# A change to a kernel

A Trainium2 kernel in raw Bass for eight cores. Each change is traced through the code before it is run; then its result is given, and at the end why.

## The inputs

From the reference program:

~~~python
kernel_name = 'mk_macaron_d1_jaxref_1024_c74e7c'
~~~

The reference program's inputs, by name, type and shape, before any split over the cores:

~~~text
L0_attn_x: float32 [8, 4096, 1024]
L0_attn_w: float32 [1024]
L0_attn_u: float32 [1024]
L0_attn_mix_k: float32 [1024]
L0_attn_mix_v: float32 [1024]
L0_attn_mix_r: float32 [1024]
L0_attn_Wk: float32 [1024, 1024]
L0_attn_Wv: float32 [1024, 1024]
L0_attn_Wr: float32 [1024, 1024]
L0_attn_Wo: float32 [1024, 1024]
L0_ffn_w_gate: float32 [4096, 1024]
L0_ffn_w_up: float32 [4096, 1024]
L0_ffn_w_down: float32 [1024, 4096]
~~~

## The kernel

This version passes the check below. Parts that the changes do not touch are left out, as marked.

~~~python
import contextlib
import numpy as np
import concourse.bass as bass
import concourse.mybir as mybir
from concourse.bass_utils import run_bass_kernel_spmd
F32 = mybir.dt.float32
BF16 = mybir.dt.bfloat16
F16 = mybir.dt.float16
F8 = mybir.dt.float8e4
ALU = mybir.AluOpType
ACT = mybir.ActivationFunctionType
AXX = mybir.AxisListType.X
P = 128
NEG = -1.0e30
RMAGIC = 12582912.0
HMAGIC = 1536.0
def _flat(t):
    return int(np.prod(t.shape[1:]))
def ap2(t, off, n, pcnt=P):
    return bass.AP(t, off, [[_flat(t), pcnt], [1, n]])
def ap3(t, off, d1, s1, d2, s2=1, pcnt=P):
    return bass.AP(t, off, [[_flat(t), pcnt], [s1, d1], [s2, d2]])
class Sig:
    def __init__(self, nc, ctx, name, table):
        self.sem = ctx.enter_context(nc.semaphore(name))
# ... lines 26 to 28 left out
    def tick(self, key=None, by=1):
        self.n += by
        if key is not None:
            self.at[key] = self.n
        return self.sem
    def val(self, key):
        return self.at[key] if self.whole else self.at.get(key, 1)
def build_pass(table, T, C, II):
    NCT = C // P
    TT = 512
    NSUB = TT // P
    NT = T // TT
    IW = 512
    NIW = II // IW
    NIC = II // P
    NST = NIW * NSUB
    ND = 8
    NJ = NIC // ND
    NW = 11
    NFIRST = 3
    UB = 4096
    XW = TT + 16
    KD = 4
    NSLOT = NCT + 2
    SLOT_FIRST = {0: 0, 1: 2, 2: 5, 3: 8, 4: 11, 5: 14, 6: 17, 7: 20, 8: 23, 9: 26}
    SLOT_LATER = {4: 0, 5: 5, 6: 10, 7: 15, 8: 20, 9: 24}
    nc = bass.Bass("TRN2", target_bir_lowering=False, dynamic_dma_scratch_size=1024)
    x_in = nc.dram_tensor("x", [T, C], F32, kind="ExternalInput").ap()
    out = nc.dram_tensor("out", [T, C], F32, kind="ExternalOutput").ap()
    wf_in = nc.dram_tensor("Wffn", [24, P, UB], F32, kind="ExternalInput").ap()
    wa_in = nc.dram_tensor("Watt", [16, P, UB // 2], F32, kind="ExternalInput").ap()
    prm_d = nc.dram_tensor("prm", [P, 5 * NCT], F32, kind="ExternalInput").ap()
    scr_f = nc.dram_tensor("scr_f", [24, P, UB], F8, kind="Internal").ap()
    scr_a = nc.dram_tensor("scr_a", [16, P, UB // 2], BF16, kind="Internal").ap()
    scr_x1 = nc.dram_tensor("scr_x1", [T, C], F32, kind="Internal").ap()
    scr_x2 = nc.dram_tensor("scr_x2", [T, C], F32, kind="Internal").ap()
    ctx = contextlib.ExitStack()
    with ctx:
        def sbt(name, shape, dt=F32):
            return ctx.enter_context(nc.sbuf_tensor(name, shape, dt))
        def sig(name):
            return Sig(nc, ctx, name, table)
        dv = sig("dve_done")
        ac = sig("act_done")
# ... lines 73 to 75 left out
        ch_in = [sig(f"chunk_landed{i}") for i in range(8)]
        q8_st = [sig(f"ternary_stored{i}") for i in range(2)]
        at_in = [sig(f"attn_chunk_landed{i}") for i in range(2)]
        at_st = [sig(f"attn_chunk_stored{i}") for i in range(2)]
        w_in = [sig(f"unit_landed{i}") for i in range(NW)]
        x_ld = sig("x_landed")
        x_st = sig("x_stored")
        xqT_in = [sig(f"xqT_landed{i}") for i in range(NSUB)]
        hqT_in = [sig(f"hqT_landed{i}") for i in range(NSUB)]
        xnT_in = [sig(f"xnT_landed{i}") for i in range(NSUB)]
        psA = ctx.enter_context(nc.psum_tensor("psA", [P, 8, 512], F32))
        def psum(bank, n, pcnt=P):
            return ap2(psA, bank * 512, n, pcnt)
# ... lines 89 to 93 left out
        ones = sbt("ones", [P, P])
        mhalf = sbt("mhalf", [P, NSUB])
        red = sbt("red", [P, 24])
        acc = sbt("acc", [P, 3])
        wmean = sbt("wmean", [P, 3])
        winv = sbt("winv", [P, 3])
        wk127 = sbt("wk127", [P, 3])
        magic = sbt("magic", [P, 1])
# ... lines 102 to 107 left out
        amax = sbt("amax", [P, NSUB])
        ainv = sbt("ainv", [P, NSUB])
        qs = sbt("qs", [P, NSUB])
        gsc = [sbt(f"gsc{f}", [P, NSUB]) for f in range(2)]
        usc = [sbt(f"usc{f}", [P, NSUB]) for f in range(2)]
        dsc = [sbt(f"dsc{f}", [P, NSUB]) for f in range(2)]
        hm = sbt("hm", [P, NSUB, NIW // 2 + 1])
        ha = sbt("ha", [P, NSUB])
        wkd = sbt("wkd", [P, 1])
        hs = sbt("hs", [P, NSUB])
        xs = sbt("xs", [P, NSUB, C])
        xqT = sbt("xqT", [P, NCT, TT], F16)
        sctx = contextlib.ExitStack()
        def sb0(name, shape, dt=F32):
            return sctx.enter_context(nc.sbuf_tensor(name, shape, dt))
        atf = [sb0(f"atf{i}", [P, UB // 2]) for i in range(2)]
        atb = [sb0(f"atb{i}", [P, UB // 2], BF16) for i in range(2)]
        sctx.close()
        kvr_sb = [sbt(nm, [P, NCT, TT], F16) for nm in ("k_sb", "v_sb", "sr_sb")]
        k_sb, v_sb, sr_sb = kvr_sb
        sctx = contextlib.ExitStack()
        wch = [sb0(f"wch{i}", [P, UB]) for i in range(8)]
        junk = sb0("junk", [P, UB], F16)
        qf = [sb0(f"qf{i}", [P, UB], F16) for i in range(2)]
        q8 = [sb0(f"q8{i}", [P, UB], F8) for i in range(2)]
        sctx.close()
        sctx = contextlib.ExitStack()
        ring = [sb0(f"ring{i}", [P, UB // 2], BF16) for i in range(NW)]
        ring8 = [r.bitcast(F8) for r in ring]
        hbuf = sb0("hbuf", [P, NSUB, II], F16)
        hqT = sb0("hqT", [P, NIC, TT], F16)
        gate = [sb0(f"gate{i}", [P, IW]) for i in range(4)]
        xnT = sb0("xnT", [P, NCT, XW], BF16)
        lrp = [sb0(f"lrp{i}", [P, NCT, TT], BF16) for i in range(2)]
        rwk = lrp[1]
        wctx = contextlib.ExitStack()
        def sb1(name, shape, dt=F32):
            return wctx.enter_context(nc.sbuf_tensor(name, shape, dt))
        ob = sb1("ob", [P, TT + 1])
        pb = sb1("pb", [P, TT + 1])
        qb = sb1("qb", [P, TT + 1])
# ... lines 149 to 153 left out
        wctx = contextlib.ExitStack()
        cen = [sb1(f"cen{i}", [P, C]) for i in range(NSUB)]
        xq = [sb1(f"xq{i}", [P, C], F16) for i in range(NSUB)]
# ... lines 157 to 159 left out
        units = []
# ... lines 161 to 171 left out
            if r >= 1:
                units += [("dn1", r - 1, k) for k in range(ND)]
        unit_no = {u: n for n, u in enumerate(units)}
        def unit_src(ph, k):
            if ph in ("gu0", "gu1"):
                return scr_f[(k % 2) * 8 + k // 2, :, :]
            if ph in ("dn0", "dn1"):
                return scr_f[16 + k, :, :]
            if ph == "kvr":
                return scr_a[k, :, :]
            return scr_a[12 + k, :, :]
        def x_rows(t, i):
            return bass.AP(t.tensor, i * TT * C, [[C, P], [P * C, NSUB], [1, C]])
        def sync_prog(e):
            e.dma_start(prm[:], prm_d[:, :]).then_inc(prm_in.tick("all", 16), 16)
            e.dma_start(xs[:], x_rows(x_in, 0)).then_inc(x_ld.tick(("lnx", 0), 16), 16)
            def chunk(m):
                e.dma_start(wch[m % 8][:], wf_in[m, :, :]).then_inc(ch_in[m % 8].tick(m, 16), 16)
            for m in range(8):
                chunk(m)
            for m in range(24):
                if m + 8 < 24:
                    e.wait_ge(dv.sem, dv.val(("t1", m)))
                    chunk(m + 8)
                e.wait_ge(dv.sem, dv.val(("tern", m)))
                e.dma_start(scr_f[m, :, :], q8[m % 2][:]).then_inc(q8_st[m % 2].tick(m, 16), 16)
            for i in range(2):
                e.wait_ge(q8_st[i].sem, q8_st[i].n)
            def cast_load(a):
                if a >= 2:
                    e.wait_ge(po.sem, po.val(("cast", a - 2)))
                e.dma_start(atf[a % 2][:], wa_in[a, :, :]).then_inc(at_in[a % 2].tick(a, 16), 16)
            def cast_store(a):
                e.wait_ge(po.sem, po.val(("cast", a)))
                e.dma_start(scr_a[a, :, :], atb[a % 2][:]).then_inc(at_st[a % 2].tick(a, 16), 16)
            def turn_xq(f, t):
                for sub in range(NSUB):
                    e.wait_ge(dv.sem, dv.val(("xq", f, t, sub)))
                    e.dma_start_transpose(ap3(xqT, sub * P, NCT, TT, P), xq[sub][:]
                                          ).then_inc(xqT_in[sub].tick((f, t), 16), 16)
            def turn_xn(t):
                for sub in range(NSUB):
                    e.wait_ge(dv.sem, dv.val(("xn", t, sub)))
                    e.dma_start_transpose(ap3(xnT, 16 + sub * P, NCT, XW, P), xn[sub][:]
                                          ).then_inc(xnT_in[sub].tick(t, 16), 16)
            def turn_hq(f, t, sub):
                e.wait_ge(dv.sem, dv.val(("hq", f, t, sub)))
                e.dma_start_transpose(ap3(hqT, sub * P, NIC, TT, P), ap2(hbuf, sub * II, II)
                                      ).then_inc(hqT_in[sub].tick((f, t), 16), 16)
            def after(ph, t, k):
                if ph in ("gu0", "gu1"):
                    f = int(ph == "gu1")
                    if k == 2 * NIW - 3:
                        turn_hq(f, t, 0)
# ... lines 226 to 231 left out
                    turn_xq(1, t - 1)
                if ph == "wo" and t == NT - 1 and k == 3:
                    turn_xq(1, t)
                if ph == "dn0" and t == 0 and k == ND - 1:
                    turn_xn(0)
                if ph == "gu1" and t + 1 < NT and k == 3:
                    turn_xn(t + 1)
                if ph == "kvr" and t + 1 < NT and k == 11:
                    turn_xq(0, t + 1)
                if ph == "gu0" and t == 0:
                    if k == 0:
                        cast_load(0)
                        cast_load(1)
                    cast_store(k)
                    if k + 2 < 16:
                        cast_load(k + 2)
                if ph == "gu0" and k == 1 and t >= 2:
                    e.wait_ge(dv.sem, dv.val(("dev", 1, t - 2, NSUB - 1)))
                    e.dma_start(x_rows(out, t - 2), xs[:]).then_inc(x_st.tick(("out", t - 2), 16), 16)
                if ph == "gu0" and k == 6 and t >= 1:
                    if t >= 2:
                        e.wait_ge(x_st.sem, x_st.val(("out", t - 2)))
                    else:
                        e.wait_ge(dv.sem, dv.val(("xread", 0, t)))
# ... lines 256 to 260 left out
                    e.wait_ge(dv.sem, dv.val(("xread", 1, t - 1)))
# ... lines 262 to 271 left out
                if ph == "dn1" and t < NT - 1 and k == 1:
                    if t + 2 < NT:
                        e.wait_ge(dv.sem, dv.val(("xread", 0, t + 2)))
# ... lines 275 to 277 left out
                    e.wait_ge(x_st.sem, x_st.val(("x2", t)))
                    e.dma_start(xs[:], x_rows(scr_x2, t)).then_inc(x_ld.tick(("d2", t), 16), 16)
                if ph == "dn1" and t == NT - 2 and k == ND - 1:
                    e.wait_ge(dv.sem, dv.val(("dev", 1, t, NSUB - 1)))
                    e.dma_start(x_rows(out, t), xs[:]).then_inc(x_st.tick(("out", t), 16), 16)
                    e.wait_ge(x_st.sem, x_st.val(("out", t)))
                    e.dma_start(xs[:], x_rows(scr_x1, t + 1)).then_inc(x_ld.tick(("wo", t + 1), 16), 16)
            e.wait_ge(dv.sem, dv.val("prep"))
            turn_xq(0, 0)
            for n, (ph, t, k) in enumerate(units):
                if n >= NW:
                    e.wait_ge(pe.sem, pe.val(("unit", n - NW)))
                    after(*units[n - NW])
                if ph in ("kvr", "wo") and t == 0:
                    a = k + (12 if ph == "wo" else 0)
                    e.wait_ge(at_st[a % 2].sem, at_st[a % 2].val(a))
                dst = ring[n % NW] if ph in ("kvr", "wo") else ring8[n % NW]
                e.dma_start(dst[:], unit_src(ph, k)).then_inc(w_in[n % NW].tick(n, 16), 16)
            for n in range(len(units) - NW, len(units)):
                e.wait_ge(pe.sem, pe.val(("unit", n)))
                after(*units[n])
            e.wait_ge(dv.sem, dv.val(("dev", 1, NT - 1, NSUB - 1)))
            e.dma_start(x_rows(out, NT - 1), xs[:]).then_inc(x_st.tick(("out", NT - 1), 16), 16)
            e.wait_ge(x_st.sem, x_st.val(("out", NT - 1)))
        def gpsimd_prog(e):
            def own():
                e.wait_ge(po.sem, po.n)
            e.memset(mhalf[:], -0.5).then_inc(po.tick(), 1)
            def root(key):
                e.wait_ge(dv.sem, dv.val(("var", key)))
                var = ap3(mv, 1, NSUB, 2, 1)
                e.tensor_scalar(ve[:], var, 1.0e-5, None, ALU.add).then_inc(po.tick(), 1)
                own()
                e.tensor_tensor(ry[:], ve[:], mhalf[:], ALU.pow).then_inc(po.tick(), 1)
                own()
                e.tensor_tensor(rt[:], ry[:], ry[:], ALU.mult).then_inc(po.tick(), 1)
                own()
                e.tensor_tensor(rt[:], rt[:], ve[:], ALU.mult).then_inc(po.tick(), 1)
                own()
                e.tensor_scalar(rt[:], rt[:], -0.5, 1.5, ALU.mult, ALU.add).then_inc(po.tick(), 1)
                own()
                e.tensor_tensor(rstd[:], ry[:], rt[:], ALU.mult).then_inc(po.tick(("rstd", key)), 1)
            root(("q", 0, 0))
            for a in range(16):
                e.wait_ge(at_in[a % 2].sem, at_in[a % 2].val(a))
                if a >= 2:
                    e.wait_ge(at_st[a % 2].sem, at_st[a % 2].val(a - 2))
                e.tensor_copy(atb[a % 2][:], atf[a % 2][:]).then_inc(po.tick(("cast", a)), 1)
            for r in range(NT + 1):
                if r >= 1:
                    root(("q", 1, r - 1))
                if r < NT:
                    root(("n", r))
                if r + 1 < NT:
                    root(("q", 0, r + 1))
        def scalar_prog(e):
            def own():
                e.wait_ge(ac.sem, ac.n)
            e.wait_ge(prm_in.sem, prm_in.val("all"))
            e.activation(wneg[:], ap2(prm, 0, NCT), ACT.Exp).then_inc(ac.tick("wexp"), 1)
            def abs_sum(m):
                e.wait_ge(ch_in[m % 8].sem, ch_in[m % 8].val(m))
                own()
                e.activation(junk[:], wch[m % 8][:], ACT.Abs, accum_out=red[:, m:m + 1]
                             ).then_inc(ac.tick(("abs", m)), 1)
            for nb in range(0, 8, 2):
                abs_sum(nb)
            for m in range(24):
                if m % 8 == 0:
                    e.wait_ge(dv.sem, dv.val(("winv", m // 8)))
                if m % 2:
                    e.wait_ge(dv.sem, dv.val(("abs", m)))
                e.activation(wch[m % 8][:], wch[m % 8][:], ACT.Identity, bias=magic[:],
                             scale=winv[:, m // 8:m // 8 + 1]).then_inc(ac.tick(("scaled", m)), 1)
                if m < 16 and m % 8 in (2, 4, 6):
                    abs_sum(m + 6)
                if m < 16 and m % 8 == 7:
                    abs_sum(m + 7)
            gate_free = [0] * 4
            def wkv_slot(t, i):
                if i < NCT:
                    b = i % 2
                    e.wait_ge(dv.sem, dv.val(("A", t, i)))
                    e.activation(ap2(eb[b], 0, 4 * TT), ap2(eb[b], 0, 4 * TT), ACT.Exp
                                 ).then_inc(ac.tick(("ex", t, i)), 1)
                if 1 <= i <= NCT:
                    b = (i - 1) % 2
                    e.wait_ge(dv.sem, dv.val(("B", t, i - 1)))
                    e.activation(dn[b][:], dn[b][:], ACT.Ln).then_inc(ac.tick(), 1)
                    own()
                    e.activation(dn[b][:], dn[b][:], ACT.Exp, scale=-1.0
                                 ).then_inc(ac.tick(("rec", t, i - 1)), 1)
            def gu(f, t, side=None):
                for n in range(NST):
                    iw, sub = n // NSUB, n % NSUB
                    e.wait_ge(pe.sem, pe.val(("g", f, t, n)))
                    if gate_free[n % 4]:
                        e.wait_ge(dv.sem, gate_free[n % 4])
                    e.activation(gate[n % 4][:], psum(2 * (n % 4), IW), ACT.Silu,
                                 scale=gsc[f][:, sub:sub + 1]).then_inc(ac.tick(("gate", f, t, n)), 1)
                    gate_free[n % 4] = dv.val(("h", f, t, n))
                    if side is not None:
                        side(n)
            for r in range(NT + 1):
                s0 = KD if r >= 2 else 0
                starts = SLOT_LATER if r >= 2 else SLOT_FIRST
                def wkv_side(n):
                    for i in range(s0, NCT + 1):
                        if starts[i + 1] == n:
                            wkv_slot(r - 1, i)
                if r < NT:
                    gu(0, r, wkv_side if r >= 1 else None)
                else:
                    for i in range(s0, NCT + 1):
                        wkv_slot(r - 1, i)
                if r >= 1:
                    gu(1, r - 1)
                if r < NT:
                    for m in range(3):
                        for dch in range(NCT):
                            e.wait_ge(pe.sem, pe.val(("kvr", r, m, dch)))
                            e.activation(ap2(kvr_sb[m], dch * TT, TT), psum((m * NCT + dch) % 8, TT),
                                         ACT.Sigmoid if m == 2 else ACT.Copy
                                         ).then_inc(ac.tick(("kvr", r, m, dch)), 1)
                if 1 <= r < NT:
                    for i in range(KD):
                        wkv_slot(r, i)
        def vector_prog(e):
            def own():
                e.wait_ge(dv.sem, dv.n)
# ... lines 408 to 411 left out
            e.memset(stQ[:], 0.0).then_inc(dv.tick(), 1)
            e.wait_ge(ac.sem, ac.val("wexp"))
            e.tensor_scalar(wneg[:], wneg[:], -1.0, None, ALU.mult).then_inc(dv.tick(), 1)
            def abs_sum(m):
                e.wait_ge(ch_in[m % 8].sem, ch_in[m % 8].val(m))
                e.tensor_reduce(red[:, m:m + 1], wch[m % 8][:], AXX, ALU.add,
                                apply_absolute_value=True).then_inc(dv.tick(("abs", m)), 1)
            for nb in range(1, 8, 2):
                abs_sum(nb)
            for m in range(24):
                oi = m // 8
                if m % 8 == 0:
                    e.wait_ge(ac.sem, ac.val(("abs", m + 6)))
                    own()
                    e.tensor_reduce(acc[:, oi:oi + 1], red[:, m:m + 8], AXX, ALU.add
                                    ).then_inc(dv.tick(("acc", oi)), 1)
                    e.wait_ge(pe.sem, pe.val(("sum", oi)))
                    e.tensor_scalar(wmean[:, oi:oi + 1], psum(oi, 1), 1.0 / (C * II), 1.0e-5,
                                    ALU.mult, ALU.max).then_inc(dv.tick(), 1)
                    own()
                    e.reciprocal(winv[:, oi:oi + 1], wmean[:, oi:oi + 1]
                                 ).then_inc(dv.tick(("winv", oi)), 1)
                    if oi < 2:
                        e.tensor_scalar(wk127[:, oi:oi + 1], wmean[:, oi:oi + 1], 1.0 / 127.0, None,
                                        ALU.mult).then_inc(dv.tick(), 1)
                    else:
                        e.tensor_scalar(wkd[:], wmean[:, 2:3], 0.5, None, ALU.mult).then_inc(dv.tick(), 1)
                b = m % 2
                e.wait_ge(ac.sem, ac.val(("scaled", m)))
                e.tensor_scalar(qf[b][:], wch[m % 8][:], RMAGIC, 1.0, ALU.subtract, ALU.min
                                ).then_inc(dv.tick(("t1", m)), 1)
                own()
                if m >= 2:
                    e.wait_ge(q8_st[b].sem, q8_st[b].val(m - 2))
                e.tensor_scalar(q8[b][:], qf[b][:], -1.0, None, ALU.max, saturate=False
                                ).then_inc(dv.tick(("tern", m)), 1)
                if m < 16 and m % 8 in (3, 5, 7):
                    abs_sum(m + 6)
                if m < 16 and m % 8 == 7:
                    abs_sum(m + 8)
            for i in range(2):
                e.wait_ge(q8_st[i].sem, q8_st[i].n)
            e.memset(hm[:], 0.0).then_inc(dv.tick("prep"), 1)
            own()
            def stats(key):
                for sub in range(NSUB):
                    for j in range(2):
                        e.bn_stats(st6[:, sub, 6 * j:6 * j + 6], ap2(xs, sub * C + 512 * j, 512)
                                   ).then_inc(dv.tick(), 1)
                    yield
                own()
                for sub in range(NSUB):
                    e.bn_aggr(mv[:, sub, :], ap3(st6, sub * 12, 2, 6, 6)
                              ).then_inc(dv.tick(("var", key)), 1)
                yield
            def ln_quant(f, t):
                for _ in stats(("q", f, t)):
                    pass
                own()
                for sub in range(NSUB):
                    e.tensor_scalar(cen[sub][:], ap2(xs, sub * C, C), mv[:, sub, 0:1], None,
                                    ALU.subtract).then_inc(dv.tick(("xread", f, t)), 1)
                own()
                for sub in range(NSUB):
                    e.tensor_reduce(amax[:, sub:sub + 1], cen[sub][:], AXX, ALU.max,
                                    apply_absolute_value=True).then_inc(dv.tick(), 1)
                own()
                e.wait_ge(po.sem, po.val(("rstd", ("q", f, t))))
                e.tensor_tensor(amax[:], amax[:], rstd[:], ALU.mult).then_inc(dv.tick(), 1)
                own()
                e.tensor_scalar(amax[:], amax[:], 1.0e-5, None, ALU.max).then_inc(dv.tick(), 1)
                own()
                e.reciprocal(ainv[:], amax[:]).then_inc(dv.tick(), 1)
                e.tensor_scalar(gsc[f][:], amax[:], wk127[:, 0:1], None, ALU.mult).then_inc(dv.tick(), 1)
                e.tensor_scalar(usc[f][:], amax[:], wk127[:, 1:2], None, ALU.mult).then_inc(dv.tick(), 1)
                own()
                e.scalar_tensor_tensor(qs[:], ainv[:], 127.0, rstd[:], ALU.mult, ALU.mult
                                       ).then_inc(dv.tick(), 1)
                own()
                for sub in range(NSUB):
                    e.tensor_scalar(xq[sub][:], cen[sub][:], qs[:, sub:sub + 1], HMAGIC,
                                    ALU.mult, ALU.add).then_inc(dv.tick(), 1)
                    own()
                    e.tensor_scalar(xq[sub][:], xq[sub][:], HMAGIC, None, ALU.subtract
                                    ).then_inc(dv.tick(("xq", f, t, sub)), 1)
# ... lines 497 to 597 left out
                e.wait_ge(ac.sem, ac.val(("kvr", t, 2, NCT - 1)))
# ... lines 599 to 602 left out
            def wkv_slot(t, i):
                if i == 0:
                    wkv_begin(t)
                if i < NCT:
                    yield from wkv_A(t, i)
                if 1 <= i <= NCT:
                    yield from wkv_B(t, i - 1)
                if i >= 2:
                    yield from wkv_C(t, i - 2)
            def wkv(t, i0, i1):
                for i in range(i0, i1):
                    yield from wkv_slot(t, i)
            def wkv_paced(t, starts, pace):
                step = 0
                for i, at in starts.items():
                    while step < at:
                        yield
                        step += 1
                    k = 0
                    for _ in wkv_slot(t, i):
                        k += 1
                        if k % pace == 0:
                            yield
                            step += 1
# ... lines 627 to 648 left out
                    e.wait_ge(ac.sem, ac.val(("gate", f, t, n)))
# ... lines 650 to 670 left out
            def down_out(f, t):
                for sub in range(NSUB):
                    e.wait_ge(pe.sem, pe.val(("dn", f, t, sub)))
                    e.scalar_tensor_tensor(ap2(xs, sub * C, C), psum(2 * sub, C), dsc[f][:, sub:sub + 1],
                                           ap2(xs, sub * C, C), ALU.mult, ALU.add
                                           ).then_inc(dv.tick(("dev", f, t, sub)), 1)
            e.wait_ge(x_ld.sem, x_ld.val(("lnx", 0)))
            ln_quant(0, 0)
            for r in range(NT + 1):
                s0 = KD if r >= 2 else 0
                if r < NT:
                    gu(0, r, iter(()) if r == 0 else wkv_paced(r - 1, SLOT_FIRST, 3) if r == 1
                       else wkv_paced(r - 1, SLOT_LATER, 2), 1)
                else:
                    for _ in wkv(r - 1, s0, NSLOT):
                        pass
                if r >= 1:
                    e.wait_ge(x_ld.sem, x_ld.val(("wo", r - 1)))
                    for sub in range(NSUB):
                        e.wait_ge(pe.sem, pe.val(("wo", r - 1, sub)))
                        e.tensor_tensor(ap2(xs, sub * C, C), psum(2 * sub, C), ap2(xs, sub * C, C), ALU.add
                                        ).then_inc(dv.tick(("x2", r - 1, sub)), 1)
                    own()
                    ln_quant(1, r - 1)
                if r < NT:
                    if r:
                        e.wait_ge(x_ld.sem, x_ld.val(("d1", r)))
                    down_out(0, r)
                    own()
                if r >= 1:
# ... lines 701 to 705 left out
                    e.wait_ge(pe.sem, pe.val(("kvr", r, 0, NCT - 1)))
# ... lines 707 to 711 left out
                if r >= 1:
                    if r < NT:
                        for _ in wkv(r, 0, KD):
                            pass
                        e.wait_ge(x_ld.sem, x_ld.val(("d2", r - 1)))
                    down_out(1, r - 1)
        def tensor_prog(e):
            e.wait_ge(dv.sem, dv.val("ones"))
            for oi in range(3):
                e.wait_ge(dv.sem, dv.val(("acc", oi)))
                e.matmul(psum(oi, 1), ones[:], acc[:, oi:oi + 1], start=True, stop=True
                         ).then_inc(pe.tick(("sum", oi)), 1)
            dv_out = [0] * 8
            ac_out = [0] * 8
            def bank(b):
                if dv_out[b]:
                    e.wait_ge(dv.sem, dv_out[b])
                if ac_out[b]:
                    e.wait_ge(ac.sem, ac_out[b])
                dv_out[b] = ac_out[b] = 0
                return b
            def landed(u):
                n = unit_no[u]
                e.wait_ge(w_in[n % NW].sem, w_in[n % NW].val(n))
                return n % NW
            def used(u):
                pe.at[("unit", unit_no[u])] = pe.n
            def gu(f, t):
                ph = f"gu{f}"
                for iw in range(NIW):
                    for sub in range(NSUB):
                        n = iw * NSUB + sub
                        b = 2 * (n % 4)
                        if iw == 0:
                            e.wait_ge(xqT_in[sub].sem, xqT_in[sub].val((f, t)))
                        for j, nm_ in ((0, "g"), (1, "u")):
                            s = landed((ph, t, 2 * iw + j)) if sub == 0 else unit_no[(ph, t, 2 * iw + j)] % NW
                            bank(b + j)
                            for ct in range(NCT):
                                mm = e.matmul(psum(b + j, IW), ap2(xqT, ct * TT + sub * P, P),
                                              bass.AP(ring8[s], ct * IW, [[UB, P], [1, IW]]),
                                              start=(ct == 0), stop=(ct == NCT - 1))
                            mm.then_inc(pe.tick((nm_, f, t, n)), 1)
                            if sub == NSUB - 1:
                                used((ph, t, 2 * iw + j))
                        ac_out[b] = ac.val(("gate", f, t, n))
                        dv_out[b + 1] = dv.val(("h", f, t, n))
            def down(f, t):
                ph = f"dn{f}"
                def block(k, sub):
                    s = unit_no[(ph, t, k)] % NW
                    for j in range(NJ):
                        for cw in range(2):
                            mm = e.matmul(psum(2 * sub + cw, 512),
                                          ap2(hqT, (k * NJ + j) * TT + sub * P, P),
                                          bass.AP(ring8[s], j * C + cw * 512, [[UB, P], [1, 512]]),
                                          start=(k == 0 and j == 0), stop=(k == ND - 1 and j == NJ - 1))
                    mm.then_inc(pe.tick(("dn", f, t, sub)), 1)
                    if sub == NSUB - 1:
                        used((ph, t, k))
# ... lines 772 to 842 left out
def kernel(L0_attn_x, L0_attn_w, L0_attn_u, L0_attn_mix_k, L0_attn_mix_v,
# ... lines 844 to 846 left out
    B, T, C = x.shape
    II = int(L0_ffn_w_gate.shape[0])
    def rows_units(w):
        w = np.asarray(w, np.float32).reshape(8, 512, 8, 128)
        return w.transpose(0, 3, 2, 1).reshape(8, 128, 4096)
    def cols_units(w, n):
        w = np.asarray(w, np.float32).reshape(C, n, -1, 128)
        return w.transpose(1, 3, 2, 0).reshape(n, 128, -1)
    def proj_units(w):
        w = np.asarray(w, np.float32).reshape(4, 2, 128, 8, 128)
        return w.transpose(0, 4, 1, 3, 2).reshape(4, 128, 2048)
# ... lines 858 to 875 left out
~~~

## The check

Each version is built for the chip and then run in the instruction-level simulator with its race detector on. The run must end, and the outputs must be finite and agree with the reference within bounds. A version can fail by a data race, a semaphore race, a deadlock, NaN or inf, wrong values, a read of memory that it has not written, or a refusal by the build. The simulator fills memory that was never written with NaN and refuses most reads of bytes that still belong to an earlier tile. The race detector takes semaphore waits and drains, with what follows from them, as order. Queue order serves between TensorE's matmuls and transposes, except in the row-tile case below; on another engine it does not order a compute instruction's write after an earlier compute instruction's read, whatever the distance. It also counts as data races, when nothing orders them, two engines on one PSUM bank and 32-partition quadrant, reads included; two matmuls from different row tiles of one tiling mode into one bank and quadrant; and two Pool instructions in which different Q7 cores both read or both write the same 16 partitions, the cores being counted from each operand's start partition. A wait on an engine's compute instruction covers its earlier compute instructions. Most reads of SBUF or PSUM bytes last written under another tensor's name are refused, padding included.

## Change 1, to the kernel above

~~~diff
--- before.py
+++ after.py
@@ -45,11 +45,13 @@
     ND = 8
     NJ = NIC // ND
     NW = 11
+    NW0 = 5
     NFIRST = 3
     UB = 4096
     XW = TT + 16
     KD = 4
     NSLOT = NCT + 2
+    SUM_BANK = (0, 1, 6)
     SLOT_FIRST = {0: 0, 1: 2, 2: 5, 3: 8, 4: 11, 5: 14, 6: 17, 7: 20, 8: 23, 9: 26}
     SLOT_LATER = {4: 0, 5: 5, 6: 10, 7: 15, 8: 20, 9: 24}
     nc = bass.Bass("TRN2", target_bir_lowering=False, dynamic_dma_scratch_size=1024)
@@ -114,6 +116,7 @@
         hm = sbt("hm", [P, NSUB, NIW // 2 + 1])
         ha = sbt("ha", [P, NSUB])
         wkd = sbt("wkd", [P, 1])
+        prepd = sbt("prepd", [P, 1])
         hs = sbt("hs", [P, NSUB])
         xs = sbt("xs", [P, NSUB, C])
         xqT = sbt("xqT", [P, NCT, TT], F16)
@@ -123,26 +126,34 @@
         atf = [sb0(f"atf{i}", [P, UB // 2]) for i in range(2)]
         atb = [sb0(f"atb{i}", [P, UB // 2], BF16) for i in range(2)]
         sctx.close()
+        sctx = contextlib.ExitStack()
+        atw = sb0("atw", [P, UB])
+        junk = sb0("junk", [P, UB], F16)
+        sctx.close()
         kvr_sb = [sbt(nm, [P, NCT, TT], F16) for nm in ("k_sb", "v_sb", "sr_sb")]
         k_sb, v_sb, sr_sb = kvr_sb
         sctx = contextlib.ExitStack()
-        wch = [sb0(f"wch{i}", [P, UB]) for i in range(8)]
-        junk = sb0("junk", [P, UB], F16)
-        qf = [sb0(f"qf{i}", [P, UB], F16) for i in range(2)]
-        q8 = [sb0(f"q8{i}", [P, UB], F8) for i in range(2)]
-        sctx.close()
-        sctx = contextlib.ExitStack()
-        ring = [sb0(f"ring{i}", [P, UB // 2], BF16) for i in range(NW)]
+        ring = [sb0(f"ring{i}", [P, UB // 2], BF16) for i in range(NW0)]
+        gate = [sb0(f"gate{i}", [P, IW]) for i in range(4)]
+        lctx = contextlib.ExitStack()
+        cen0 = [lctx.enter_context(nc.sbuf_tensor(f"cen0{i}", [P, C], F32)) for i in range(NSUB)]
+        xq0 = [lctx.enter_context(nc.sbuf_tensor(f"xq0{i}", [P, C], F16)) for i in range(NSUB)]
+        lctx.close()
+        hbuf = sb0("hbuf", [P, NSUB, II], F16)
+        wctx = contextlib.ExitStack()
+        def sb1(name, shape, dt=F32):
+            return wctx.enter_context(nc.sbuf_tensor(name, shape, dt))
+        wch = [ap2(sb1(f"wch{i}", [P, UB]), 0, UB) for i in range(6)] + [ap2(atw, 0, UB), ap2(xs, 0, UB)]
+        qf = sb1("qf", [P, UB], F16)
+        q8 = [sb1(f"q8{i}", [P, UB], F8) for i in range(2)]
+        wctx.close()
+        ring += [sb0(f"ring{i}", [P, UB // 2], BF16) for i in range(NW0, NW)]
         ring8 = [r.bitcast(F8) for r in ring]
-        hbuf = sb0("hbuf", [P, NSUB, II], F16)
         hqT = sb0("hqT", [P, NIC, TT], F16)
-        gate = [sb0(f"gate{i}", [P, IW]) for i in range(4)]
         xnT = sb0("xnT", [P, NCT, XW], BF16)
         lrp = [sb0(f"lrp{i}", [P, NCT, TT], BF16) for i in range(2)]
         rwk = lrp[1]
         wctx = contextlib.ExitStack()
-        def sb1(name, shape, dt=F32):
-            return wctx.enter_context(nc.sbuf_tensor(name, shape, dt))
         ob = sb1("ob", [P, TT + 1])
         pb = sb1("pb", [P, TT + 1])
         qb = sb1("qb", [P, TT + 1])
@@ -172,6 +183,13 @@
             if r >= 1:
                 units += [("dn1", r - 1, k) for k in range(ND)]
         unit_no = {u: n for n, u in enumerate(units)}
+        N0 = 2 * NIW
+        def slot(n):
+            return n % NW0 if n < N0 else (5, 6, 7, 8, 9, 10, 1, 2, 3, 4, 0)[(n - N0) % NW]
+        def before(n):
+            if n < N0:
+                return n - NW0
+            return N0 - NW0 + n - N0 - (NW - NW0) if n < N0 + NW else n - NW
         def unit_src(ph, k):
             if ph in ("gu0", "gu1"):
                 return scr_f[(k % 2) * 8 + k // 2, :, :]
@@ -186,17 +204,10 @@
             e.dma_start(prm[:], prm_d[:, :]).then_inc(prm_in.tick("all", 16), 16)
             e.dma_start(xs[:], x_rows(x_in, 0)).then_inc(x_ld.tick(("lnx", 0), 16), 16)
             def chunk(m):
-                e.dma_start(wch[m % 8][:], wf_in[m, :, :]).then_inc(ch_in[m % 8].tick(m, 16), 16)
-            for m in range(8):
-                chunk(m)
-            for m in range(24):
-                if m + 8 < 24:
-                    e.wait_ge(dv.sem, dv.val(("t1", m)))
-                    chunk(m + 8)
+                e.dma_start(wch[m % 8], wf_in[m, :, :]).then_inc(ch_in[m % 8].tick(m, 16), 16)
+            def ternary_store(m):
                 e.wait_ge(dv.sem, dv.val(("tern", m)))
                 e.dma_start(scr_f[m, :, :], q8[m % 2][:]).then_inc(q8_st[m % 2].tick(m, 16), 16)
-            for i in range(2):
-                e.wait_ge(q8_st[i].sem, q8_st[i].n)
             def cast_load(a):
                 if a >= 2:
                     e.wait_ge(po.sem, po.val(("cast", a - 2)))
@@ -204,10 +215,10 @@
             def cast_store(a):
                 e.wait_ge(po.sem, po.val(("cast", a)))
                 e.dma_start(scr_a[a, :, :], atb[a % 2][:]).then_inc(at_st[a % 2].tick(a, 16), 16)
-            def turn_xq(f, t):
+            def turn_xq(f, t, src=xq):
                 for sub in range(NSUB):
                     e.wait_ge(dv.sem, dv.val(("xq", f, t, sub)))
-                    e.dma_start_transpose(ap3(xqT, sub * P, NCT, TT, P), xq[sub][:]
+                    e.dma_start_transpose(ap3(xqT, sub * P, NCT, TT, P), src[sub][:]
                                           ).then_inc(xqT_in[sub].tick((f, t), 16), 16)
             def turn_xn(t):
                 for sub in range(NSUB):
@@ -218,6 +229,8 @@
                 e.wait_ge(dv.sem, dv.val(("hq", f, t, sub)))
                 e.dma_start_transpose(ap3(hqT, sub * P, NIC, TT, P), ap2(hbuf, sub * II, II)
                                       ).then_inc(hqT_in[sub].tick((f, t), 16), 16)
+            CAST_AT = ([("gu0", k) for k in range(11, 16)] + [("dn0", k) for k in range(ND)]
+                       + [("kvr", k) for k in range(3)])
             def after(ph, t, k):
                 if ph in ("gu0", "gu1"):
                     f = int(ph == "gu1")
@@ -232,19 +245,19 @@
                     turn_xq(1, t - 1)
                 if ph == "wo" and t == NT - 1 and k == 3:
                     turn_xq(1, t)
+                if ph == "gu0" and t == 0 and k == 15:
+                    e.dma_start(xs[:], x_rows(x_in, 0)).then_inc(x_ld.tick(("d1", 0), 16), 16)
                 if ph == "dn0" and t == 0 and k == ND - 1:
                     turn_xn(0)
                 if ph == "gu1" and t + 1 < NT and k == 3:
                     turn_xn(t + 1)
                 if ph == "kvr" and t + 1 < NT and k == 11:
                     turn_xq(0, t + 1)
-                if ph == "gu0" and t == 0:
-                    if k == 0:
-                        cast_load(0)
-                        cast_load(1)
-                    cast_store(k)
-                    if k + 2 < 16:
-                        cast_load(k + 2)
+                if t == 0 and (ph, k) in CAST_AT:
+                    a = CAST_AT.index((ph, k))
+                    cast_store(a)
+                    if a + 2 < 16:
+                        cast_load(a + 2)
                 if ph == "gu0" and k == 1 and t >= 2:
                     e.wait_ge(dv.sem, dv.val(("dev", 1, t - 2, NSUB - 1)))
                     e.dma_start(x_rows(out, t - 2), xs[:]).then_inc(x_st.tick(("out", t - 2), 16), 16)
@@ -282,17 +295,47 @@
                     e.dma_start(x_rows(out, t), xs[:]).then_inc(x_st.tick(("out", t), 16), 16)
                     e.wait_ge(x_st.sem, x_st.val(("out", t)))
                     e.dma_start(xs[:], x_rows(scr_x1, t + 1)).then_inc(x_ld.tick(("wo", t + 1), 16), 16)
-            e.wait_ge(dv.sem, dv.val("prep"))
-            turn_xq(0, 0)
-            for n, (ph, t, k) in enumerate(units):
-                if n >= NW:
-                    e.wait_ge(pe.sem, pe.val(("unit", n - NW)))
-                    after(*units[n - NW])
+            used_up = [0]
+            def unit_load(n):
+                ph, t, k = units[n]
+                if before(n) >= 0:
+                    e.wait_ge(pe.sem, pe.val(("unit", before(n))))
+                    while used_up[0] <= before(n):
+                        used_up[0] += 1
+                        after(*units[used_up[0] - 1])
+                if t == 0 and ph in ("gu0", "dn0"):
+                    m = (k % 2) * 8 + k // 2 if ph == "gu0" else 16 + k
+                    e.wait_ge(q8_st[m % 2].sem, q8_st[m % 2].val(m))
                 if ph in ("kvr", "wo") and t == 0:
                     a = k + (12 if ph == "wo" else 0)
                     e.wait_ge(at_st[a % 2].sem, at_st[a % 2].val(a))
-                dst = ring[n % NW] if ph in ("kvr", "wo") else ring8[n % NW]
-                e.dma_start(dst[:], unit_src(ph, k)).then_inc(w_in[n % NW].tick(n, 16), 16)
+                dst = ring[slot(n)] if ph in ("kvr", "wo") else ring8[slot(n)]
+                e.dma_start(dst[:], unit_src(ph, k)).then_inc(w_in[slot(n)].tick(n, 16), 16)
+            for m in range(7):
+                chunk(m)
+            e.wait_ge(dv.sem, dv.val(("xread", 0, 0)))
+            chunk(7)
+            for m in range(16):
+                e.wait_ge(dv.sem, dv.val(("t1", m)))
+                chunk(m + 8)
+                ternary_store(m)
+                if m == 0:
+                    turn_xq(0, 0, xq0)
+                if 9 <= m <= 11:
+                    unit_load(2 * (m - 9))
+                    if m < 11:
+                        unit_load(2 * (m - 9) + 1)
+            for n in range(NW0, N0):
+                unit_load(n)
+                if n >= 11:
+                    ternary_store(n + 5)
+            for m in range(21, 24):
+                ternary_store(m)
+            e.wait_ge(dv.sem, dv.val("prep"))
+            cast_load(0)
+            cast_load(1)
+            for n in range(N0, len(units)):
+                unit_load(n)
             for n in range(len(units) - NW, len(units)):
                 e.wait_ge(pe.sem, pe.val(("unit", n)))
                 after(*units[n])
@@ -317,17 +360,22 @@
                 e.tensor_scalar(rt[:], rt[:], -0.5, 1.5, ALU.mult, ALU.add).then_inc(po.tick(), 1)
                 own()
                 e.tensor_tensor(rstd[:], ry[:], rt[:], ALU.mult).then_inc(po.tick(("rstd", key)), 1)
-            root(("q", 0, 0))
-            for a in range(16):
+            def cast(a):
                 e.wait_ge(at_in[a % 2].sem, at_in[a % 2].val(a))
                 if a >= 2:
                     e.wait_ge(at_st[a % 2].sem, at_st[a % 2].val(a - 2))
                 e.tensor_copy(atb[a % 2][:], atf[a % 2][:]).then_inc(po.tick(("cast", a)), 1)
+            root(("q", 0, 0))
+            for a in range(14):
+                cast(a)
             for r in range(NT + 1):
                 if r >= 1:
                     root(("q", 1, r - 1))
                 if r < NT:
                     root(("n", r))
+                if r == 0:
+                    cast(14)
+                    cast(15)
                 if r + 1 < NT:
                     root(("q", 0, r + 1))
         def scalar_prog(e):
@@ -338,21 +386,34 @@
             def abs_sum(m):
                 e.wait_ge(ch_in[m % 8].sem, ch_in[m % 8].val(m))
                 own()
-                e.activation(junk[:], wch[m % 8][:], ACT.Abs, accum_out=red[:, m:m + 1]
+                e.activation(junk[:], wch[m % 8], ACT.Abs, accum_out=red[:, m:m + 1]
                              ).then_inc(ac.tick(("abs", m)), 1)
+            def scaled(m):
+                if m % 8 == 0:
+                    e.wait_ge(dv.sem, dv.val(("winv", m // 8)))
+                if m % 2 and m < 16:
+                    e.wait_ge(dv.sem, dv.val(("abs", m)))
+                own()
+                e.activation(wch[m % 8], wch[m % 8], ACT.Identity, bias=magic[:],
+                             scale=winv[:, m // 8:m // 8 + 1]).then_inc(ac.tick(("scaled", m)), 1)
             for nb in range(0, 8, 2):
                 abs_sum(nb)
-            for m in range(24):
-                if m % 8 == 0:
-                    e.wait_ge(dv.sem, dv.val(("winv", m // 8)))
-                if m % 2:
-                    e.wait_ge(dv.sem, dv.val(("abs", m)))
-                e.activation(wch[m % 8][:], wch[m % 8][:], ACT.Identity, bias=magic[:],
-                             scale=winv[:, m // 8:m // 8 + 1]).then_inc(ac.tick(("scaled", m)), 1)
-                if m < 16 and m % 8 in (2, 4, 6):
+            for m in range(8):
+                scaled(m)
+                if m in (2, 4, 6):
                     abs_sum(m + 6)
-                if m < 16 and m % 8 == 7:
-                    abs_sum(m + 7)
+            abs_sum(14)
+            for m in range(8, 11):
+                scaled(m)
+            def prep_side(n):
+                if n < 5:
+                    scaled(11 + n)
+                elif n < 19 and (n - 5) % 2 == 0:
+                    abs_sum(16 + (n - 5) // 2)
+                elif n == 18:
+                    abs_sum(23)
+                elif 20 <= n < 28:
+                    scaled(16 + n - 20)
             gate_free = [0] * 4
             def wkv_slot(t, i):
                 if i < NCT:
@@ -386,7 +447,7 @@
                         if starts[i + 1] == n:
                             wkv_slot(r - 1, i)
                 if r < NT:
-                    gu(0, r, wkv_side if r >= 1 else None)
+                    gu(0, r, wkv_side if r >= 1 else prep_side)
                 else:
                     for i in range(s0, NCT + 1):
                         wkv_slot(r - 1, i)
@@ -414,45 +475,48 @@
             e.tensor_scalar(wneg[:], wneg[:], -1.0, None, ALU.mult).then_inc(dv.tick(), 1)
             def abs_sum(m):
                 e.wait_ge(ch_in[m % 8].sem, ch_in[m % 8].val(m))
-                e.tensor_reduce(red[:, m:m + 1], wch[m % 8][:], AXX, ALU.add,
+                e.tensor_reduce(red[:, m:m + 1], wch[m % 8], AXX, ALU.add,
                                 apply_absolute_value=True).then_inc(dv.tick(("abs", m)), 1)
-            for nb in range(1, 8, 2):
-                abs_sum(nb)
-            for m in range(24):
-                oi = m // 8
-                if m % 8 == 0:
-                    e.wait_ge(ac.sem, ac.val(("abs", m + 6)))
-                    own()
-                    e.tensor_reduce(acc[:, oi:oi + 1], red[:, m:m + 8], AXX, ALU.add
-                                    ).then_inc(dv.tick(("acc", oi)), 1)
-                    e.wait_ge(pe.sem, pe.val(("sum", oi)))
-                    e.tensor_scalar(wmean[:, oi:oi + 1], psum(oi, 1), 1.0 / (C * II), 1.0e-5,
-                                    ALU.mult, ALU.max).then_inc(dv.tick(), 1)
-                    own()
-                    e.reciprocal(winv[:, oi:oi + 1], wmean[:, oi:oi + 1]
-                                 ).then_inc(dv.tick(("winv", oi)), 1)
-                    if oi < 2:
-                        e.tensor_scalar(wk127[:, oi:oi + 1], wmean[:, oi:oi + 1], 1.0 / 127.0, None,
-                                        ALU.mult).then_inc(dv.tick(), 1)
-                    else:
-                        e.tensor_scalar(wkd[:], wmean[:, 2:3], 0.5, None, ALU.mult).then_inc(dv.tick(), 1)
+            def weight_mean(oi):
+                e.wait_ge(ac.sem, ac.val(("abs", 8 * oi + (7 if oi == 2 else 6))))
+                own()
+                e.tensor_reduce(acc[:, oi:oi + 1], red[:, 8 * oi:8 * oi + 8], AXX, ALU.add
+                                ).then_inc(dv.tick(("acc", oi)), 1)
+                e.wait_ge(pe.sem, pe.val(("sum", oi)))
+                e.tensor_scalar(wmean[:, oi:oi + 1], psum(SUM_BANK[oi], 1), 1.0 / (C * II), 1.0e-5,
+                                ALU.mult, ALU.max).then_inc(dv.tick(("summed", oi)), 1)
+                own()
+                e.reciprocal(winv[:, oi:oi + 1], wmean[:, oi:oi + 1]).then_inc(dv.tick(("winv", oi)), 1)
+                if oi < 2:
+                    e.tensor_scalar(wk127[:, oi:oi + 1], wmean[:, oi:oi + 1], 1.0 / 127.0, None,
+                                    ALU.mult).then_inc(dv.tick(), 1)
+                else:
+                    e.tensor_scalar(wkd[:], wmean[:, 2:3], 0.5, None, ALU.mult).then_inc(dv.tick(), 1)
+            def ternary(m):
                 b = m % 2
+                own()
                 e.wait_ge(ac.sem, ac.val(("scaled", m)))
-                e.tensor_scalar(qf[b][:], wch[m % 8][:], RMAGIC, 1.0, ALU.subtract, ALU.min
+                e.tensor_scalar(qf[:], wch[m % 8], RMAGIC, 1.0, ALU.subtract, ALU.min
                                 ).then_inc(dv.tick(("t1", m)), 1)
                 own()
                 if m >= 2:
                     e.wait_ge(q8_st[b].sem, q8_st[b].val(m - 2))
-                e.tensor_scalar(q8[b][:], qf[b][:], -1.0, None, ALU.max, saturate=False
+                e.tensor_scalar(q8[b][:], qf[:], -1.0, None, ALU.max, saturate=False
                                 ).then_inc(dv.tick(("tern", m)), 1)
-                if m < 16 and m % 8 in (3, 5, 7):
-                    abs_sum(m + 6)
-                if m < 16 and m % 8 == 7:
-                    abs_sum(m + 8)
-            for i in range(2):
-                e.wait_ge(q8_st[i].sem, q8_st[i].n)
-            e.memset(hm[:], 0.0).then_inc(dv.tick("prep"), 1)
-            own()
+            def prep_rest():
+                for m in range(10, 16):
+                    ternary(m)
+                    yield
+                for _ in range(12):
+                    yield
+                weight_mean(2)
+                yield
+                for m in range(16, 24):
+                    ternary(m)
+                    yield
+                for i in range(2):
+                    e.wait_ge(q8_st[i].sem, q8_st[i].val(22 + i))
+                e.memset(prepd[:], 0.0).then_inc(dv.tick("prep"), 1)
             def stats(key):
                 for sub in range(NSUB):
                     for j in range(2):
@@ -464,7 +528,7 @@
                     e.bn_aggr(mv[:, sub, :], ap3(st6, sub * 12, 2, 6, 6)
                               ).then_inc(dv.tick(("var", key)), 1)
                 yield
-            def ln_quant(f, t):
+            def ln_quant(f, t, cen=cen, xq=xq):
                 for _ in stats(("q", f, t)):
                     pass
                 own()
@@ -482,8 +546,9 @@
                 e.tensor_scalar(amax[:], amax[:], 1.0e-5, None, ALU.max).then_inc(dv.tick(), 1)
                 own()
                 e.reciprocal(ainv[:], amax[:]).then_inc(dv.tick(), 1)
-                e.tensor_scalar(gsc[f][:], amax[:], wk127[:, 0:1], None, ALU.mult).then_inc(dv.tick(), 1)
-                e.tensor_scalar(usc[f][:], amax[:], wk127[:, 1:2], None, ALU.mult).then_inc(dv.tick(), 1)
+                if t or f:
+                    e.tensor_scalar(gsc[f][:], amax[:], wk127[:, 0:1], None, ALU.mult).then_inc(dv.tick(), 1)
+                    e.tensor_scalar(usc[f][:], amax[:], wk127[:, 1:2], None, ALU.mult).then_inc(dv.tick(), 1)
                 own()
                 e.scalar_tensor_tensor(qs[:], ainv[:], 127.0, rstd[:], ALU.mult, ALU.mult
                                        ).then_inc(dv.tick(), 1)
@@ -675,11 +740,27 @@
                                            ap2(xs, sub * C, C), ALU.mult, ALU.add
                                            ).then_inc(dv.tick(("dev", f, t, sub)), 1)
             e.wait_ge(x_ld.sem, x_ld.val(("lnx", 0)))
-            ln_quant(0, 0)
+            ln_quant(0, 0, cen0, xq0)
+            for nb in range(1, 8, 2):
+                abs_sum(nb)
+            weight_mean(0)
+            for m in range(8):
+                ternary(m)
+                if m in (3, 5, 7):
+                    abs_sum(m + 6)
+            abs_sum(15)
+            weight_mean(1)
+            own()
+            e.tensor_scalar(gsc[0][:], amax[:], wk127[:, 0:1], None, ALU.mult).then_inc(dv.tick("gsc0"), 1)
+            e.tensor_scalar(usc[0][:], amax[:], wk127[:, 1:2], None, ALU.mult).then_inc(dv.tick(), 1)
+            for m in range(8, 10):
+                ternary(m)
+            for sub in range(NSUB):
+                e.wait_ge(xqT_in[sub].sem, xqT_in[sub].val((0, 0)))
             for r in range(NT + 1):
                 s0 = KD if r >= 2 else 0
                 if r < NT:
-                    gu(0, r, iter(()) if r == 0 else wkv_paced(r - 1, SLOT_FIRST, 3) if r == 1
+                    gu(0, r, prep_rest() if r == 0 else wkv_paced(r - 1, SLOT_FIRST, 3) if r == 1
                        else wkv_paced(r - 1, SLOT_LATER, 2), 1)
                 else:
                     for _ in wkv(r - 1, s0, NSLOT):
@@ -693,8 +774,7 @@
                     own()
                     ln_quant(1, r - 1)
                 if r < NT:
-                    if r:
-                        e.wait_ge(x_ld.sem, x_ld.val(("d1", r)))
+                    e.wait_ge(x_ld.sem, x_ld.val(("d1", r)))
                     down_out(0, r)
                     own()
                 if r >= 1:
@@ -717,10 +797,13 @@
                     down_out(1, r - 1)
         def tensor_prog(e):
             e.wait_ge(dv.sem, dv.val("ones"))
-            for oi in range(3):
+            def weight_sum(oi):
                 e.wait_ge(dv.sem, dv.val(("acc", oi)))
-                e.matmul(psum(oi, 1), ones[:], acc[:, oi:oi + 1], start=True, stop=True
+                e.matmul(psum(SUM_BANK[oi], 1), ones[:], acc[:, oi:oi + 1], start=True, stop=True
                          ).then_inc(pe.tick(("sum", oi)), 1)
+            weight_sum(0)
+            weight_sum(1)
+            e.wait_ge(dv.sem, dv.val(("summed", 1)))
             dv_out = [0] * 8
             ac_out = [0] * 8
             def bank(b):
@@ -732,8 +815,8 @@
                 return b
             def landed(u):
                 n = unit_no[u]
-                e.wait_ge(w_in[n % NW].sem, w_in[n % NW].val(n))
-                return n % NW
+                e.wait_ge(w_in[slot(n)].sem, w_in[slot(n)].val(n))
+                return slot(n)
             def used(u):
                 pe.at[("unit", unit_no[u])] = pe.n
             def gu(f, t):
@@ -745,7 +828,7 @@
                         if iw == 0:
                             e.wait_ge(xqT_in[sub].sem, xqT_in[sub].val((f, t)))
                         for j, nm_ in ((0, "g"), (1, "u")):
-                            s = landed((ph, t, 2 * iw + j)) if sub == 0 else unit_no[(ph, t, 2 * iw + j)] % NW
+                            s = landed((ph, t, 2 * iw + j)) if sub == 0 else slot(unit_no[(ph, t, 2 * iw + j)])
                             bank(b + j)
                             for ct in range(NCT):
                                 mm = e.matmul(psum(b + j, IW), ap2(xqT, ct * TT + sub * P, P),
@@ -756,10 +839,14 @@
                                 used((ph, t, 2 * iw + j))
                         ac_out[b] = ac.val(("gate", f, t, n))
                         dv_out[b + 1] = dv.val(("h", f, t, n))
+                        if f == 0 and t == 0 and n == 18:
+                            bank(6)
+                            weight_sum(2)
+                            dv_out[6] = dv.val(("summed", 2))
             def down(f, t):
                 ph = f"dn{f}"
                 def block(k, sub):
-                    s = unit_no[(ph, t, k)] % NW
+                    s = slot(unit_no[(ph, t, k)])
                     for j in range(NJ):
                         for cw in range(2):
                             mm = e.matmul(psum(2 * sub + cw, 512),
~~~

### Trace

1. Hunks in order.
 - Constants: `NW0 = 5`, `SUM_BANK = (0, 1, 6)`; a new `prepd`.
 - Layout: `atw` and `junk` go into the scope after `atf`/`atb`; `ring0..4`, `gate`, `cen0`/`xq0`, `hbuf` come next; `wch` is six buffers plus `atw` and `xs`; one `qf`; `ring5..10` follow `hbuf`.
 - `slot`, `before`: new ring order.
 - Sync: the prep is interleaved with the gu0 unit loads; `CAST_AT` moves the attention casts from gu0 units 0..15 to gu0 11..15, dn0 0..7, kvr 0..2; `xs` is reloaded under `("d1", 0)`.
 - Pool: casts 0..13 first, 14 and 15 after `root(("n", 0))`.
 - ACT: `prep_side`. DVE: `weight_mean`, `ternary`, `prep_rest`; the `hm` memset is gone.
 - PE: `weight_sum(2)` after n = 18, bank 6.

2. Does the ring reuse a slot too early? For n < 16 the slot is n % 5 and `before` is n - 5. From 16 both branches give n - 11. Units 16..21 take fresh slots 5..10. Unit 22 takes slot 1, last held by unit 11 = 22 - 11; unit 26 takes slot 0, held by 15; unit 27 takes slot 5, held by 16. Each load waits for the right PE unit. Slots 5..10 overlay `wch0` and half of `wch1`, and unit 16 is issued after `dv.val("prep")`, which follows ternary 23 and the last stores. Closed.

3. Is the scheduling circular? Units 0 and 1 load at m = 9 and need stores 0 and 8, both already issued. t1(10) comes from DVE's first side step, which units 0 and 1 feed; units 2, 3 load at m = 10, unit 4 at m = 11; t1(15) comes at n = 5, for which units 2 and 3 suffice. Store 16 follows the load of unit 11; ternary 16 needs ACT's `scaled(16)` at n = 20, which uses units 10 and 11. Store 20 follows unit 15. Assuming one side step per n, as the last argument 1 suggests (the body of `gu` on DVE is left out), nothing waits on itself.

4. `weight_sum(2)` on bank 6: last user before n = 18 is n = 15 (2 * 3). `bank(6)` waits gate 15, and `dv_out[6] = dv.val(("summed", 2))` guards n = 19. ACT's `abs_sum(23)` runs at its n = 18, after gate 18, so DVE can reach acc 2. Banks 0 and 1 are guarded by `("summed", 1)`. Closed.

5. `xs` as `wch[7]`: `chunk(7)` waits `("xread", 0, 0)`, after the statistics. Its last reader is ternary 23, before `prep`; the reload happens in `after` of gu0 unit 15, at load 26, later than the prep wait. `down_out(0, 0)` waits for `("d1", 0)`. Closed.

6. `xq0`/`cen0` overlay `hbuf`: DVE waits all four `xqT_in` values before `gu(0, 0)`, so the transposes have read `xq0`. `gsc[0]` is read by ACT gate 0, which follows PE, which follows unit 0, loaded after t1(9), later on DVE than `gsc0`. Closed. For one `qf`, `ternary` begins with `own()`. Closed.

7. The `hm` memset removal: whether all five columns are written before `quant_h` reads them is in left-out lines; no guess. Space: 48 KiB (`xs`, `xqT`, kvr) + 20 ring + 8 gate + 32 `hbuf` + 112 prep = 220 KiB plus small tensors, some left out, against 224 KiB less a small scratch. The total cannot be formed exactly; nothing printed shows an overflow.

8. What lies under `atf` and `atb`? The scope gives `atf0` bytes 0-8K, `atf1` 8-16K, `atb0` 16-20K, `atb1` 20-24K; after `sctx.close()`, `kvr_sb` is allocated from the same point: `k_sb` 8 KiB on `atf0`, `v_sb` on `atf1`, `sr_sb` on `atb0` and `atb1`. Formerly all casts belonged to gu0 units 0..15, ahead of any projection output. `atw`/`junk` on these bytes are finished before `prep`, and `cast_load(0)` follows it, so that part is safe.

9. When do the last casts run now? In `CAST_AT`, index 5 is dn0 0, 12 is dn0 7, 13..15 are kvr 0..2. Thus `after("dn0", 0, 7)`, run at load 34 (34 - 11 = 23), first does `turn_xn(0)`, then `cast_store(12)` and `cast_load(14)`, a DMA into `atf[0]`. `after("kvr", 0, 0)`, run at load 35 once PE has finished unit 24, does `cast_store(13)` and `cast_load(15)` into `atf[1]`. Pool's `cast(14)` follows `root(("n", 0))`, so it cannot close a loop, but it is late.

10. When is `k_sb` written? ACT: `e.wait_ge(pe.sem, pe.val(("kvr", r, m, dch)))`, then an activation into `kvr_sb[m]`. The first, m = 0, dch 0, needs only unit 24, two of the eight dch per unit. Units 24..33 (kvr 0..9) are already loaded before load 34, so Sync holds none of them back.

11. Is there an order between `cast_load(14)`/`cast(14)` on `atf0` and ACT's first write of `k_sb`? The PE side waits for unit 24's landing, transposes issued before `cast_load(14)`, DVE work on `xnT`, and bank releases. The lerp and projection bodies are left out, but the diff leaves them unchanged and adds no wait there. Pool's only step DVE needs here is `rstd` for `("n", 0)`, earlier on Pool than cast 14. In the printed ACT loop no `po` or `at_st` wait appears. Issue order on Sync also gives nothing: the transposes landing say nothing of a later DMA, and the Trainium skill's DMA page states that two DMAs through one engine are not ordered and only the full semaphore count shows landing. So the DMA write of `atf0`, Pool's read of it and ACT's write of `k_sb` are unordered.

12. The others repeat it. `cast_load(15)` starts after kvr unit 0 is finished, while units 28..31 let ACT write `v_sb` on the same bytes as `atf1`. `cast(14)` writes `atb0`, which is `sr_sb` dch 0..3, fed by units 32 and 33, already loaded. The wo loads wait for `at_st` 14 and 15, but that protects only `scr_a`, not `k_sb`. The suspicion stands.

13. Could another outcome be met first? If ACT wins in time, `cast(14)` would read bytes under another tensor's name, or k, v would be corrupted; these depend on timing. The missing order holds on every schedule. The earlier ring, bank and prep changes closed. The forecast is a data race in SBUF between the late attention casts and the first `k_sb`/`v_sb`/`sr_sb` writes, with an out-of-name read second and the near-full SBUF a remote third.

Verdict before the run: it fails with a data race (chance of passing: 9 in 100).

### Result

The version failed with a data race.

~~~text
RaceCondition: Single-core race (core 0)
WRITE(k_sb) without proper synchronization with prior op READ(atf0) which is Pool instruction #32, but this WRITE is only synchronized with Pool instructions through #31.
Prior Instruction I-1787 :  PL TensorCopy out=[dt.bfloat16@atb0_set:[[2048, 128], [1, 2048]]] in=[dt.float32@atf0_set:[[2048, 128], [1, 2048]]]  update:S[pool_done]++1
Current Instruction I-2259 : ACT Activation out=[dt.float16@k_sb_set:[[4096, 128], [1, 512]]] in=[dt.float32@psA_set:[[4096, 128], [1, 512]], 0, 1, 0] func=ActivationFunctionType.Copy  update:S[act_done]++1
~~~

## Trying a fix

Step 11 of the trace found this fault. The prior READ(atf0), Pool #32, is likely `cast(14)`, and #31 the `rstd` of `("n", 0)`; the unordered WRITE(k_sb) is ACT's first Copy. ACT must wait for both final `at_st` counts, which also covers step 12's cases.

~~~diff
--- before.py
+++ after.py
@@ -455,4 +455,7 @@
                     gu(1, r - 1)
                 if r < NT:
+                    if r == 0:
+                        for i in range(2):
+                            e.wait_ge(at_st[i].sem, at_st[i].val(14 + i))
                     for m in range(3):
                         for dch in range(NCT):
~~~

Stores 14 and 15 follow their casts, and those follow their loads, so all accesses under the old names precede `k_sb`. The new risk is a deadlock: store 15 needs PE to finish kvr unit 2. The first eight outputs use eight different banks, so units 0 to 2 need no ACT copy, assuming the left-out bodies wait only on DVE. Nothing is allocated. A hidden later race or an unwritten `hm` column weighs less. Chance of passing: 83 in 100.

The patched version passed the check.

The run confirms that the two ACT waits order the accesses and that no deadlock follows; the patched version was not run on a chip. They cure the fault. The first `k_sb` copy, which of the four cast buffers shares bytes with `atf0` alone, now waits for store 15 too, so its overlap with the last casts is given up. The forecast guessed at left-out bodies. No other printed place needs mending.

## Why change 1 failed

The deciding rule is that two engines touching the same bytes, at least one of them writing, need a chain of waits and drains, with what follows from them, that covers the earlier access. A wait on a Pool compute instruction covers that instruction and Pool's earlier compute instructions, not its later ones. Before the change all 16 casts preceded `root(("n", 0))` on Pool, so the chain through its `rstd`, whose consumer is left out, likely covered them. A chip would be exposed too: the Trainium skill's architecture page calls unsynchronised concurrent access to the same memory a real hazard.

The trace in hindsight. The forecast was right. Step 11 decided it: the printed ACT loop has no `po` or `at_st` wait, and Pool's `rstd` for `("n", 0)` is earlier than cast 14. Steps 8 to 10 gave the overlay and the late casts; `cast_load(14)` at load 34 and units 24..33 recount correctly. Steps 3, 7 and 11 rested partly on left-out bodies (DVE's `gu`, `quant_h`, the lerp and projection bodies). The build settles the space doubt of step 7. The patched version keeps the ring, bank and `hm` changes, so those doubts close for the simulator. It also keeps the late cast schedule. Step 12's `atf1`/`v_sb` and `atb0`/`sr_sb` pairs were not reported; the patch orders them too.

To carry over. When staging work is moved later in a kernel whose staging buffers share bytes with later tensors, trace from the last use of each staging buffer to the first write of the overlaying tensor, and check that the waits and drains, with what follows from them, reach that use: a wait on an engine covers a compute instruction's use if it is on that instruction or a later compute instruction, and a wait on a DMA must be for its full count.
